# A change to a kernel

A Trainium2 kernel in raw Bass. Each change is traced through the code before it is run; then its result is given, and at the end why.

## The inputs

The reference program's inputs, by name, type and shape:

~~~text
x: float32 [32, 100, 128]
ctx_1024: float32 [32, 1444, 128]
mask_Bx1xSxS2_ik1: int32 [32, 1, 100, 1444]
mask_BxSxS2_ik1: int32 [32, 100, 1444]
mask_B_ik0: int32 [32]
g_xattn: float32 [4]
g_ffn: float32 [4]
L0_xattn_Wq: float32 [128, 128]
L0_xattn_bq: float32 [128]
L0_xattn_Wk: float32 [128, 128]
L0_xattn_bk: float32 [128]
L0_xattn_Wv: float32 [128, 128]
L0_xattn_bv: float32 [128]
L0_xattn_Wo: float32 [128, 128]
L0_xattn_bo: float32 [128]
L0_ffn_router_w: float32 [8, 128]
L0_ffn_rg: float32 [8, 128, 512]
L0_ffn_ru: float32 [8, 128, 512]
L0_ffn_rd: float32 [8, 512, 128]
L0_ffn_sg: float32 [128, 1024]
L0_ffn_su: float32 [128, 1024]
L0_ffn_sd: float32 [1024, 128]
L1_xattn_W_v: float32 [8, 8]
L1_xattn_W_o: float32 [128, 128]
L1_ffn_gw: float32 [128, 32]
L1_ffn_gb: float32 [32]
L1_ffn_w1: float32 [32, 128, 64]
L1_ffn_b1: float32 [32, 64]
L1_ffn_w3: float32 [32, 128, 64]
L1_ffn_b3: float32 [32, 64]
L1_ffn_w2: float32 [32, 64, 128]
L1_ffn_b2: float32 [32, 128]
L1_ffn_sw1: float32 [128, 128]
L1_ffn_sb1: float32 [128]
L1_ffn_sw3: float32 [128, 128]
L1_ffn_sb3: float32 [128]
L1_ffn_sw2: float32 [128, 128]
L1_ffn_sb2: float32 [128]
L2_xattn_Wq: float32 [128, 128]
L2_xattn_bq: float32 [128]
L2_xattn_Wk: float32 [128, 128]
L2_xattn_bk: float32 [128]
L2_xattn_Wv: float32 [128, 128]
L2_xattn_bv: float32 [128]
L2_xattn_ln_gamma: float32 [128]
L2_xattn_ln_beta: float32 [128]
L2_ffn_router_w: float32 [8, 128]
L2_ffn_gate_w: float32 [8, 352, 128]
L2_ffn_up_w: float32 [8, 352, 128]
L2_ffn_down_w: float32 [8, 128, 352]
L3_xattn_Wq: float32 [128, 128]
L3_xattn_Wk: float32 [128, 128]
L3_xattn_Wv: float32 [128, 128]
L3_xattn_Wo: float32 [128, 128]
L3_ffn_W_r: float32 [128, 128]
L3_ffn_W_k: float32 [128, 128]
L3_ffn_W_v: float32 [128, 128]
L3_ffn_mu_r: float32 [128]
L3_ffn_mu_k: float32 [128]
~~~

## The kernel

This version passes the check below. Parts that the changes do not touch are left out, as marked.

~~~python
import numpy as np
from contextlib import ExitStack
import concourse.bass as bass
from concourse import mybir
F32 = mybir.dt.float32
F32R = mybir.dt.float32r
BF16 = mybir.dt.bfloat16
I32 = mybir.dt.int32
ALU = mybir.AluOpType
ACT = mybir.ActivationFunctionType
AX = mybir.AxisListType
B = 32
S = 100
D = 128
# ... lines 15 to 17 left out
GROUPS = 4
HALF = HEADS // 2
KT = -(-KEYS // D)
LAST = KEYS - (KT - 1) * D
# ... lines 22 to 24 left out
BLK = 4
TOK = BLK * S
NBLK = B // BLK
FAR = -1.0e30
def bc(ap, axis, n):
    ap = ap.unsqueeze(axis)
    shape = list(ap.shape)
    shape[axis] = n
    return ap.broadcast_to(shape)
def needed(value):
    return not isinstance(value, int) or value > 0
# ... lines 36 to 39 left out
        self.nc, self.ctx, self.prefix, self.sems = nc, ctx, prefix, []
        ctx.callback(self.clear)
    def sb(self, name, shape, dt=F32):
        return self.ctx.enter_context(self.nc.sbuf_tensor(f"{self.prefix}_{name}", shape, dt))
    def ps(self, name, shape, dt=F32):
        return self.ctx.enter_context(self.nc.psum_tensor(f"{self.prefix}_{name}", shape, dt))
    def sem(self, name):
        self.sems.append(self.nc.alloc_semaphore(f"{self.prefix}_{name}"))
        return self.sems[-1]
# ... lines 49 to 51 left out
            def _(pool):
                self.nc.clear_and_free_semaphores(self.sems)
# ... lines 54 to 84 left out
        st = m.sb("stats", [S, B, 6])
        mean = m.sb("mean", [S, B])
        rstd = m.sb("rstd", [S, B])
        tmp = m.sb("tmp", [S, 4, B])
        xn = m.sb("xn", [S, 2, BLK, D])
        pt = [m.ps(f"pt{i}", [D, TOK]) for i in range(2)]
        dve_step = m.sem("dve_step")
        var_ready = m.sem("var_ready")
        root_ready = m.sem("root_ready")
        xn_ready = m.sem("xn_ready")
        turned = m.sem("turned")
        stored = m.sem("stored")
        block = ctx.enter_context(nc.Block())
# ... lines 98 to 100 left out
            def step(ins):
                steps[0] += 1
                ins.then_inc(dve_step, 1)
                dve.wait_ge(dve_step, steps[0])
# ... lines 105 to 118 left out
        def _(act):
            act.wait_ge(var_ready, 1)
            nc.scalar.activation(tmp[:, 3, :], tmp[:, 0, :], ACT.Sqrt).then_inc(root_ready, 1)
            with act.Fori(0, NBLK // 2) as n:
                for p in range(2):
                    act.wait_ge(turned, n * 2 * BLK + (p + 3) * BLK)
                    nc.scalar.activation(xnT[:, bass.ds((n * 2 + p) * TOK, TOK)], pt[p][:, :],
                                         ACT.Copy).then_inc(stored, 1)
# ... lines 127 to 139 left out
def attention_phase(nc, name, x, xnT, ident, w, dram, scale, gate, mask=None, lens=None):
    with ExitStack() as ctx:
        m = Memory(nc, ctx, name)
        sb, ps, sem = m.sb, m.ps, m.sem
# ... lines 144 to 171 left out
        NP = 4
# ... lines 173 to 206 left out
        weights_in = sem("weights_in")
# ... lines 208 to 222 left out
        dve_step = sem("dve_step")
# ... lines 224 to 229 left out
        block = ctx.enter_context(nc.Block())
# ... lines 231 to 510 left out
            def step(ins):
                steps["at"] += 1
                ins.then_inc(dve_step, 1)
                dve.wait_ge(dve_step, steps["at"])
# ... lines 515 to 673 left out
        def _(pe):
# ... lines 675 to 770 left out
            def concat_turn(b):
                to = ring("concat", b)
                pe.wait_ge(norm_ready, b + 1)
                pe.transpose(to[:, 0:S], concat[:, :], ident[0:S, 0:S]).then_inc(mx_full, 1)
# ... lines 775 to 824 left out
                    if u == V01_AT and b + 1 < B:
                        v_proj("v01", b + 1)
                    if u == V2_AT and b + 1 < B:
                        v_proj("v2", b + 1)
                    if u == K0_AT and b + 2 < B:
                        k_proj("k0", b + 2)
                    if u == K12_AT and b + 2 < B:
                        k_proj("k12", b + 2)
            pv_mm(B - 1, UNITS - 2)
            pv_mm(B - 1, UNITS - 1)
# ... lines 835 to 841 stand in the diff
Y_AT = LAG + 1
def ffn_phase(nc, name, x, ident, w, kind, gate, scratch):
    E = {"capacity": 8, "groups": 32, "first": 8}[kind]
    shared = {"capacity": 8, "groups": 1, "first": 0}[kind]
    routed = {"capacity": 32, "groups": 16, "first": 22}[kind]
    C = shared + routed
    NW = {"capacity": 8, "groups": 16, "first": 22}[kind]
    with ExitStack() as ctx:
        m = Memory(nc, ctx, name)
        sb, ps, sem = m.sb, m.ps, m.sem
        wg_lo, wg_hi = sb("wg_lo", [D, C, D], F32R), sb("wg_hi", [D, C, D], F32R)
        wu_lo, wu_hi = sb("wu_lo", [D, C, D], F32R), sb("wu_hi", [D, C, D], F32R)
        whole = sb("whole", [D, 2, 3, GROUP, D])
        wd_lo, wd_hi = sb("wd_lo", [D, C, D], F32R), sb("wd_hi", [D, C, D], F32R)
        router = sb("router", [D, E])
        before_ = sb("before", [S, S])
        lower = sb("lower", [S, 8, 8])
        rev = sb("rev", [S, E])
        PARTS = [(c, min(C, c + GROUP)) for c in range(0, C, GROUP)]
# ... lines 861 to 873 left out
        st = sb("stats", [S, B, 6])
        mean = sb("mean", [S, B])
        rstd = sb("rstd", [S, B])
        rms = sb("rms", [S, B])
        tmp = sb("tmp", [S, 4, B])
        xn = sb("xn", [S, BLK, D])
        xT = sb("xT", [D, TOK])
        xh, xl = sb("xh", [D, 2, TOK], F32R), sb("xl", [D, 2, TOK], F32R)
        prob = sb("prob", [S, BLK, E])
        expo = sb("expo", [S, BLK, E])
        masked = sb("masked", [S, BLK, E])
        hit = sb("hit", [S, BLK, E])
        key = sb("key", [S, BLK, E])
        chosen = sb("chosen", [S, BLK, E])
        weight = sb("weight", [S, BLK, E])
        col = sb("col", [S, 8, BLK])
        duel = sb("duel", [S, BLK, 8, 8])
        tie = sb("tie", [S, BLK, 8, 8])
        rank = sb("rank", [S, BLK, 8])
        pairs = sb("pairs", [S, BLK * 8, 6])
        group = sb("group", [S, BLK, 8])
        seen = sb("seen", [S, BLK + 1, 8])
        ones = sb("ones", [S, S])
        wT = sb("wT", [E, 2, TOK])
        wb = sb("wb", [D, 2, NW, TOK])
        NH = 4
        gs = sb("gs", [D, 2, TOK])
        hb = sb("hb", [D, NH + C % 2, TOK])
        hh, hl = sb("hh", [D, 2, TOK], F32R), sb("hl", [D, 2, TOK], F32R)
        yT = sb("yT", [D, TOK])
        p_g = [ps(f"g{i}", [D, 512]) for i in range(2)]
        p_u = [ps(f"u{i}", [D, 512]) for i in range(2)]
        p_y = ps("y", [D, 512])
        p_t = ps("t", [D, 512])
        p_r = ps("r", [D, 512])
        p_w = ps("w", [D, 512])
        passed = sem("passed_sp")
        weights_in = sem("weights_in")
        part_in = [sem(f"part_in{i}") for i in range(2)]
        rounded, w_split, xh_ready, xl_ready = sem("rounded"), sem("w_split"), sem("xh_ready"), sem("xl_ready")
        dve_step = sem("dve_step")
        var_ready, root_ready = sem("var_ready"), sem("root_ready")
        xn_ready, xn_turned, xT_ready = sem("xn_ready"), sem("xn_turned"), sem("xT_ready")
        logits_ready, shifted_ready, expo_ready = sem("logits_ready"), sem("shifted_ready"), sem("expo_ready")
        chosen_ready, place_ready, weight_ready = sem("chosen_ready"), sem("place_ready"), sem("weight_ready")
        w_turned, wT_ready, wT_out, wb_in = sem("w_turned"), sem("wT_ready"), sem("wT_out"), sem("wb_in")
        gu_ready, silu_ready, h_ready, hw_ready, down_done = (sem("gu_ready"), sem("silu_ready"), sem("h_ready"),
                                                             sem("hw_ready"), sem("down_done"))
        hh_ready, hl_ready = sem("hh_ready"), sem("hl_ready")
        yT_ready, y_turned, x_done = sem("yT_ready"), sem("y_turned"), sem("x_done")
        block = ctx.enter_context(nc.Block())
# ... lines 925 to 968 left out
            def part_load(p):
                c0, c1 = PARTS[p]
                if needed(3 * (p - 1)):
                    sp.wait_ge(w_split, 3 * (p - 1))
                for k, key_ in enumerate(("wg", "wu", "wd")):
                    sp.dma_start(whole[:, p % 2, k, 0:c1 - c0, :], w[key_][:, c0:c1, :]).then_inc(part_in[p % 2], 16)
# ... lines 975 to 1040 left out
            def round_weights(p):
                act.wait_ge(part_in[p % 2], 48 * (p // 2 + 1))
                c0, c1 = PARTS[p]
                act.activation(wg_hi[:, c0:c1, :], whole[:, p % 2, 0, 0:c1 - c0, :], ACT.Copy).then_inc(rounded, 1)
                act.activation(wu_hi[:, c0:c1, :], whole[:, p % 2, 1, 0:c1 - c0, :], ACT.Copy).then_inc(rounded, 1)
                act.activation(wd_hi[:, c0:c1, :], whole[:, p % 2, 2, 0:c1 - c0, :], ACT.Copy).then_inc(rounded, 1)
# ... lines 1047 to 1054 left out
            def result(n):
                act.wait_ge(down_done, C * num(n) + C)
                if needed(num(n)):
                    act.wait_ge(y_turned, num(n))
                act.activation(yT[:, :], p_y[:, 0:TOK], ACT.Identity, bias=bshared[:, 0:1] if biased else 0.0).then_inc(yT_ready, 1)
            def silu(n, c):
                act.wait_ge(gu_ready, C * num(n) + c + 1)
                if needed(C * num(n) + (c - 1 if c >= 2 else 0)):
                    act.wait_ge(h_ready, C * num(n) + (c - 1 if c >= 2 else 0))
                act.activation(gs[:, c % 2, :], p_g[c % 2][:, 0:TOK], ACT.Silu,
                               bias=bg[:, c:c + 1] if biased else 0.0).then_inc(silu_ready, 1)
# ... lines 1066 to 1090 left out
            def step(ins):
                steps["at"] += 1
                ins.then_inc(dve_step, 1)
                dve.wait_ge(dve_step, steps["loop"] + steps["at"])
# ... lines 1095 to 1207 left out
            def split_weights(p):
                c0, c1 = PARTS[p]
                for k, (low, upper) in enumerate(((wg_lo, wg_hi), (wu_lo, wu_hi), (wd_lo, wd_hi))):
                    dve.wait_ge(rounded, 3 * p + k + 1)
                    nc.vector.tensor_tensor(low[:, c0:c1, :], whole[:, p % 2, k, 0:c1 - c0, :],
                                            upper[:, c0:c1, :].bitcast(F32), ALU.subtract).then_inc(w_split, 1)
# ... lines 1214 to 1227 left out
            def hidden_low(n, c):
                dve.wait_ge(hh_ready, C * num(n) + c + 1)
                nc.vector.tensor_tensor(hl[:, half(n, c), :], hb[:, slot(n, c), :], hh[:, half(n, c), :].bitcast(F32),
                                        ALU.subtract).then_inc(hl_ready, 1)
# ... lines 1232 to 1267 left out
        def _(pe):
            pe.wait_ge(weights_in, LOADED)
            def prepare(n, part):
                if part == 0:
                    for j in range(BLK):
                        pe.wait_ge(xn_ready, BLK * num(n) + j + 1)
                        ins = pe.transpose(p_t[:, j * S:(j + 1) * S], xn[:, j, :], ident[0:S, 0:S])
                    ins.then_inc(xn_turned, 1)
                if part == 1:
                    pe.wait_ge(xT_ready, num(n) + 1)
# ... lines 1278 to 1282 left out
                    ins.then_inc(logits_ready, 1)
                if part == 2 and kind == "capacity":
                    pe.wait_ge(chosen_ready, num(n) + 1)
                    place = p_r[0:S, 256:256 + BLK * E]
                    pe.matmul(place, before_[:, :], chosen[:, :, :].rearrange("p b e -> p (b e)"), start=True, stop=False)
                    pe.matmul(place, ones[:, :], seen[:, 0:BLK, :].rearrange("p b e -> p (b e)"), start=False,
                              stop=True).then_inc(place_ready, 1)
# ... lines 1290 to 1298 left out
            def product(out_, hi, lo, upper, lower_, start=True, stop=True):
                pe.matmul(out_, lo, upper, start=start, stop=False)
                pe.matmul(out_, hi, lower_, start=False, stop=False)
                return pe.matmul(out_, hi, upper, start=False, stop=stop)
            def gate_up(n, c):
                if c == 0:
                    pe.wait_ge(xl_ready, num(n) + 1)
                if opening(n) and c % GROUP == 0:
                    pe.wait_ge(w_split, 3 * (c // GROUP) + 3)
                before = C * num(n) + (c - 1 if c >= 2 else 0)
                if needed(before):
                    pe.wait_ge(silu_ready, before)
                product(p_g[c % 2][:, 0:TOK], wg_hi[:, c, :], wg_lo[:, c, :], xh[:, par(n), :], xl[:, par(n), :])
                if needed(before):
                    pe.wait_ge(h_ready, before)
                product(p_u[c % 2][:, 0:TOK], wu_hi[:, c, :], wu_lo[:, c, :], xh[:, par(n), :], xl[:, par(n), :]).then_inc(gu_ready, 1)
            def down(n, c):
                if c == 0:
                    if needed(num(n)):
                        pe.wait_ge(yT_ready, num(n))
                if c == 1 and biased:
                    pe.matmul(p_y[:, 0:TOK], bd[:, :], wT[:, par(n), :], start=False, stop=False)
                pe.wait_ge(hl_ready, C * num(n) + c + 1)
                product(p_y[:, 0:TOK], wd_hi[:, c, :], wd_lo[:, c, :], hh[:, half(n, c), :], hl[:, half(n, c), :],
                        start=(c == 0), stop=(c == C - 1)).then_inc(down_done, 1)
            def y_turn(n, last):
                pe.wait_ge(yT_ready, num(n) + 1)
                pe.wait_ge(wT_ready, num(n) + (1 if last else 2))
                for j in range(BLK):
                    ins = pe.transpose(p_w[0:S, j * D:(j + 1) * D], yT[:, j * S:(j + 1) * S], ident[:, :])
                ins.then_inc(y_turned, 1)
            def iteration(n, more):
                for c in range(C):
# ... lines 1332 to 1334 left out
                        prepare(nxt(n, 1), AT["pe"].index(c))
                    gate_up(n, c)
                    if c >= LAG or not opening(n):
                        down(*earlier(n, c, LAG))
                if not more:
                    for c in range(C - LAG, C):
                        down(n, c)
                    y_turn(n, True)
            def prologue(n):
# ... lines 1344 to 1349 stand in the diff
        m = Memory(nc, ctx, name)
        sb, ps, sem = m.sb, m.ps, m.sem
        wq, wkT, wv = sb("wq", [D, D]), sb("wkT", [D, D]), sb("wv", [D, D])
        bq, bk, bv = sb("bq", [D, 1]), sb("bk", [D, 1]), sb("bv", [S, D])
        gamma, beta = sb("gamma", [S, D]), sb("beta", [S, D])
        loads = [(wq[:, :], w["wq"]), (wkT[:, :], w["wkT"]), (wv[:, :], w["wv"]), (bq[:, :], w["bq"]), (bk[:, :], w["bk"]),
                 (bv[:, :], w["bv"].partition_broadcast(S)), (gamma[:, :], w["gamma"].partition_broadcast(S)),
                 (beta[:, :], w["beta"].partition_broadcast(S))]
        LOADED = 16 * len(loads)
        ctxT = sb("ctxT", [D, 2, KEYS])
# ... lines 1360 to 1375 left out
        st = sb("stats", [S, B, 6])
        mean, rstd, tmp = sb("mean", [S, B]), sb("rstd", [S, B]), sb("tmp", [S, 4, B])
        p_s = [ps(f"scores{i}", [S, 512]) for i in range(NCH)]
        p_t = [ps(f"turned{i}", [D, 512]) for i in range(2)]
# ... lines 1380 to 1383 left out
        weights_in = sem("weights_in")
# ... lines 1385 to 1390 left out
        turned, turned_out, pv_done, oT_ready = sem("turned"), sem("turned_out"), sem("pv_done"), sem("oT_ready")
        wv_done, con_ready, dve_step = sem("wv_done"), sem("con_ready"), sem("dve_step")
        var_ready, root_ready = sem("var_ready"), sem("root_ready")
        normed, scaled, shifted = sem("normed"), sem("scaled"), sem("shifted")
        block = ctx.enter_context(nc.Block())
# ... lines 1396 to 1406 left out
        def _(sp):
            for dst, src in loads:
                sp.dma_start(dst, src).then_inc(weights_in, 16)
# ... lines 1410 to 1500 left out
            def step(ins):
                steps["at"] += 1
                ins.then_inc(dve_step, 1)
                dve.wait_ge(dve_step, steps["loop"] + steps["at"])
# ... lines 1505 to 1662 left out
def channel_mix_phase(nc, name, x, xnT, ident, w, gate):
    with ExitStack() as ctx:
        m = Memory(nc, ctx, name)
        sb, ps, sem = m.sb, m.ps, m.sem
# ... lines 1667 to 1677 left out
        p_y = [ps(f"y{i}", [S, 512]) for i in range(2)]
        weights_in = sem("weights_in")
        rest_ready, old_ready, mix_ready = sem("rest_ready"), sem("old_ready"), sem("mix_ready")
        rk_done, gate_ready, pos_ready, act_ready = sem("rk_done"), sem("gate_ready"), sem("pos_ready"), sem("act_ready")
        v_done, y_ready, turned, x_done, zeroed = sem("v_done"), sem("y_ready"), sem("turned"), sem("x_done"), sem("zeroed")
        block = ctx.enter_context(nc.Block())
# ... lines 1684 to 1692 left out
        def _(sp):
            for dst, src in loads:
                sp.dma_start(dst, src).then_inc(weights_in, 16)
        @block.gpsimd
        def _(pool):
            pool.memset(old[:, :, :, :, 0:1], 0.0).then_inc(zeroed, 1)
            pool.wait_ge(weights_in, 16 * len(loads))
            pool.tensor_scalar(rest[:, :], mu[:, :], -1.0, 1.0, ALU.mult, ALU.add).then_inc(rest_ready, 1)
# ... lines 1701 to 1738 left out
            def product(n):
                dve.wait_ge(gate_ready, num(n) + 1)
                dve.wait_ge(v_done, num(n) + 1)
                if needed(num(n) - 1):
                    dve.wait_ge(turned, num(n) - 1)
                nc.vector.tensor_tensor(y[:, par(n), :], p_v[par(n)][:, 0:TOK], gated[:, par(n), :], ALU.mult).then_inc(y_ready, 1)
# ... lines 1745 to 1764 left out
        def _(pe):
# ... lines 1766 to 1772 left out
            def value(n):
# ... lines 1774 to 1776 left out
                pe.matmul(p_v[par(n)][:, 0:TOK], wv[:, :], pos[:, par(n), :], start=True, stop=True).then_inc(v_done, 1)
            def turn(n):
                pe.wait_ge(y_ready, num(n) + 1)
                if needed(num(n) - 1):
                    pe.wait_ge(x_done, num(n) - 1)
                for j in range(BLK):
                    ins = pe.transpose(p_y[par(n)][:, j * D:(j + 1) * D], y[:, par(n), j * S:(j + 1) * S], ident[:, :])
                ins.then_inc(turned, 1)
            pe.wait_ge(weights_in, 16 * len(loads))
# ... lines 1786 to 1800 left out
def setup_phase(nc, A, x, ident, gates):
    with ExitStack() as ctx:
# ... lines 1803 to 1806 left out
        block = ctx.enter_context(nc.Block())
        @block.sync
        def _(sp):
            sp.dma_start(x[:, :, :], A["x"]).then_inc(loaded, 16)
            sp.dma_start(ident[:, :], A["ident"]).then_inc(loaded, 16)
            sp.dma_start(g[:, :], A["gates"].partition_broadcast(D)).then_inc(loaded, 16)
            sp.wait_ge(loaded, 48)
        @block.scalar
        def _(act):
            act.wait_ge(loaded, 48)
            nc.scalar.activation(gates[:, :], g[:, :], ACT.Tanh).then_inc(done, 1)
def store_phase(nc, x, out):
    with ExitStack() as ctx:
        stored = ctx.enter_context(nc.semaphore("x_stored"))
        block = ctx.enter_context(nc.Block())
        @block.sync
        def _(sp):
            sp.dma_start(out, x[:, :, :]).then_inc(stored, 16)
            sp.wait_ge(stored, 16)
def flamingo_kernel(nc, A, out):
    with ExitStack() as ctx:
        x = ctx.enter_context(nc.sbuf_tensor("x_res", [S, B, D], F32))
        ident = ctx.enter_context(nc.sbuf_tensor("ident", [D, D], F32))
        gates = ctx.enter_context(nc.sbuf_tensor("gates", [D, 8], F32))
        setup_phase(nc, A, x, ident, gates)
        dram = {"ctxT": A["ctxT"]}
        with nc.sbuf_tensor("xnT_a0", [D, B * S], F32) as xnT:
            layernorm_transposed(nc, "ln_a0", x, xnT, ident)
            w = {k: A["a0_" + k] for k in ("wq", "wk", "wv", "wo", "bq", "bk", "bv", "bo")} | {"blk": A["blk"]}
            attention_phase(nc, "a0", x, xnT, ident, w, dram, DK ** -0.5, gates[0:S, 0:1])
        scratch = [nc.dram_tensor(f"weights_by_token{i}", [32, TOK], F32, kind="Internal").ap() for i in range(2)]
        def ffn(name, kind, layer):
            keys = ("wg", "wu", "wd", "router") + (("bg", "bu", "bd", "bshared", "brouter") if kind == "groups" else ())
# ... lines 1840 to 1846 stand in the diff
            attention_phase(nc, "a1", x, xnT, ident, w, dram, D ** -0.5, gates[0:S, 1:2], mask=(A["mask1"], A["mask1T"]))
        ffn("f1", "groups", 1)
        with nc.sbuf_tensor("xnT_a2", [D, B * S], F32) as xnT:
            layernorm_transposed(nc, "ln_a2", x, xnT, ident)
            w = {k: A["a2_" + k] for k in ("wq", "wkT", "wv", "bq", "bk", "bv", "gamma", "beta")}
            wide_attention_phase(nc, "a2", x, xnT, ident, w, dram | {"mask2": A["mask2"], "ctxn": A["ctxn"]}, gates[0:S, 2:3])
        ffn("f2", "first", 2)
        with nc.sbuf_tensor("xnT_a3", [D, B * S], F32) as xnT:
            layernorm_transposed(nc, "ln_a3", x, xnT, ident)
            w = {k: A["a3_" + k] for k in ("wq", "wk", "wv", "wo")} | {k: A[k] for k in ("blk", "keyno", "iota")}
            attention_phase(nc, "a3", x, xnT, ident, w, dram, DK ** -0.5, gates[0:S, 3:4], lens=A["lens"])
        with nc.sbuf_tensor("xnT_f3", [D, B * S], F32) as xnT:
# ... lines 1859 to 1862 left out
def host_layout(np, inp):
# ... lines 1864 to 1869 left out
    rows = np.arange(D)
    L["blk"] = np.concatenate([(rows[:, None] % 32 // DK == np.arange(4)), (rows[:, None] % 16 == np.arange(HEADS))],
                              axis=1).astype(np.float32)
# ... lines 1873 to 1894 left out
    def first(w):
        return w.reshape(D, -1, D)
# ... lines 1897 to 1937 left out
~~~

## The check

Each version is built for the chip and then run in the instruction-level simulator with its race detector on. The run must end, and the outputs must be finite and agree with the reference within bounds. A version can fail by a data race, a semaphore race, a deadlock, NaN or inf, wrong values, a read of memory that it has not written, or a refusal by the build. The simulator fills memory that was never written with NaN and refuses most reads of bytes that still belong to an earlier tile.

## Change 1, to the kernel above

~~~diff
--- before.py
+++ after.py
@@ -835,7 +835,6 @@
             out_turn(B - 1)
             concat_turn(B - 1)
             out_proj(B - 1)
-CAPACITY = int(1.25 * B * S / 8)
 GROUP = 2
 SPLIT_LAG = 2
 LAG = 3
@@ -1344,6 +1343,537 @@
                 for part in range(4):
                     prepare(n, part)
             all_blocks(pe, prologue, iteration)
+CAPACITY = int(1.25 * B * S / 8)
+SLOT = CAPACITY // 4
+ROW = 132
+FULL = 1 << 20
+QUARTERS = 4
+QB = B // QUARTERS
+def dispatched_ffn_phase(nc, name, x, ident, w, gate, rows_by_slot, rows_by_token):
+    E = 8
+    SHARED, OWN = 8, 4
+    PART = 2
+    AHEAD = 3
+    SPLIT_LAG, DOWN_LAG, Y_LAG, TURN_LAG = 2, 3, 4, 5
+    dense = SHARED * NBLK
+    TILES = dense + OWN * E
+    RINGS = SHARED + OWN * AHEAD
+    LOADS = 2
+    U32 = mybir.dt.uint32
+    with ExitStack() as ctx:
+        m = Memory(nc, ctx, name)
+        sb, ps, sem = m.sb, m.ps, m.sem
+        wg_lo, wg_hi = sb("wg_lo", [D, RINGS, D], F32R), sb("wg_hi", [D, RINGS, D], F32R)
+        wu_lo, wu_hi = sb("wu_lo", [D, RINGS, D], F32R), sb("wu_hi", [D, RINGS, D], F32R)
+        wd_lo, wd_hi = sb("wd_lo", [D, RINGS, D], F32R), sb("wd_hi", [D, RINGS, D], F32R)
+        whole = sb("whole", [D, 2, 3, PART, D])
+        router = sb("router", [D, E])
+        before_ = sb("before", [S, S])
+        lower = sb("lower", [S, 8, 8])
+        st = sb("stats", [S, B, 6])
+        mean = sb("mean", [S, B])
+        rstd = sb("rstd", [S, B])
+        rms = sb("rms", [S, B])
+        tmp = sb("tmp", [S, 4, B])
+        rows = sb("rows", [S, B * 2 * ROW])
+        sent = rows[:, :].rearrange("p (b k r) -> p b k r", b=B, k=2)
+        back = rows[:, 0:2 * B * D].rearrange("p (k r) -> p k r", k=2)
+        xT = sb("xT", [D, 2, TOK])
+        xh, xl = sb("xh", [D, NBLK, TOK], F32R), sb("xl", [D, NBLK, TOK], F32R)
+        prob = sb("prob", [S, QB, E])
+        expo = sb("expo", [S, QB, E])
+        col = sb("col", [S, 3, QB])
+        duel = sb("duel", [S, QB, E, E])
+        tie = sb("tie", [S, QB, E, E])
+        rank = sb("rank", [S, QB, E])
+        pick = sb("pick", [S, 2, QB, E])
+        picked = sb("picked", [S, 2, QB, E])
+        chosen = sb("chosen", [S, QB, E])
+        carry = sb("carry", [S, E])
+        count = sb("count", [S, E])
+        limit = sb("limit", [S, E])
+        late = sb("late", [S, QB, E])
+        place = sb("place", [S, QB, E])
+        slot_f = sb("slot_f", [S, 2, QB])
+        slots = sb("slots", [S, QUARTERS, 2, QB], U32)
+        pair = sb("pair", [S, 2, QB])
+        ones = sb("ones", [S, S])
+        blank = sb("blank", [SLOT, ROW])
+        zero = sb("zero", [S, D])
+        got = sb("got", [SLOT, 3, 4, ROW])
+        gh, gl = sb("gh", [D, 2, CAPACITY], F32R), sb("gl", [D, 2, CAPACITY], F32R)
+        NH = 4
+        gs = sb("gs", [D, 2, CAPACITY])
+        hb = sb("hb", [D, NH, CAPACITY])
+        hh, hl = sb("hh", [D, 2, CAPACITY], F32R), sb("hl", [D, 2, CAPACITY], F32R)
+        yT = sb("yT", [D, CAPACITY])
+        yg = sb("yg", [SLOT, 2, 4, D])
+        p_g = [ps(f"g{i}", [D, 512]) for i in range(2)]
+        p_u = [ps(f"u{i}", [D, 512]) for i in range(2)]
+        p_y = ps("y", [D, 512])
+        p_t = ps("t", [D, 512])
+        p_r = ps("r", [S, 512])
+        p_w = ps("w", [D, 512])
+        weights_in = sem("weights_in")
+        part_in = [sem(f"part_in{i}") for i in range(2)]
+        blank_made, inited = sem("blank_made"), sem("inited")
+        consts_made = sem("consts_made")
+        rounded, w_split = sem("rounded"), sem("w_split")
+        dve_step = sem("dve_step")
+        var_ready, root_ready = sem("var_ready"), sem("root_ready")
+        xn_ready, copied, turned = sem("xn_ready"), sem("copied"), sem("turned")
+        xT_ready, xh_ready, xl_ready = sem("xT_ready"), sem("xh_ready"), sem("xl_ready")
+        logits_ready, shifted_ready, expo_ready = sem("logits_ready"), sem("shifted_ready"), sem("expo_ready")
+        chosen_ready, place_ready, slots_ready = sem("chosen_ready"), sem("place_ready"), sem("slots_ready")
+        sent_in = sem("sent_in")
+        got_in = [sem(f"got_in{i}") for i in range(3)]
+        gu_ready, silu_ready, h_ready, down_done = sem("gu_ready"), sem("silu_ready"), sem("h_ready"), sem("down_done")
+        hh_ready, hl_ready = sem("hh_ready"), sem("hl_ready")
+        yT_ready, y_turned, y_done = sem("yT_ready"), sem("y_turned"), sem("y_done")
+        put = [sem(f"put{i}") for i in range(3)]
+        back_in = [sem(f"back_in{i}") for i in range(QUARTERS)]
+        block = ctx.enter_context(nc.Block())
+        groups = NBLK + E
+        def group(g):
+            return g // SHARED if g < dense else NBLK + (g - dense) // OWN
+        def width(mth):
+            return TOK if mth < NBLK else CAPACITY
+        def final(mth):
+            return SHARED * (mth + 1) - 1 if mth < NBLK else dense + OWN * (mth - NBLK + 1) - 1
+        def first(g):
+            return g % SHARED == 0 if g < dense else (g - dense) % OWN == 0
+        def weights_of(g):
+            if g < dense:
+                return g % SHARED
+            return SHARED + (g - dense) % (OWN * AHEAD)
+        def ended(g):
+            if 0 <= g < TILES and final(group(g)) == g:
+                return group(g)
+            return None
+        shared_parts = SHARED // PART
+        PARTS = (SHARED + OWN * E) // PART
+        def part_home(p):
+            if p < shared_parts:
+                return PART * p
+            return SHARED + PART * ((p - shared_parts) % (OWN * AHEAD // PART))
+        def part_of(g):
+            if g < SHARED:
+                return g // PART if g % PART == 0 else None
+            if g >= dense and (g - dense) % PART == 0:
+                return shared_parts + (g - dense) // PART
+            return None
+        per = OWN // PART
+        part_at = {}
+        for p in range(1, shared_parts):
+            part_at[PART * (p - 1)] = p
+        for p in range(shared_parts, PARTS):
+            e, half = divmod(p - shared_parts, per)
+            if e < AHEAD:
+                part_at[dense // 2 + 4 * (p - shared_parts)] = p
+            else:
+                part_at[dense + OWN * (e - 2) + 2 + 2 * half] = p
+        def x_splits(mth):
+            if mth < NBLK:
+                return xh[:, mth, :], xl[:, mth, :]
+            return gh[:, mth % 2, :], gl[:, mth % 2, :]
+        turn_at = {dense: NBLK}
+        for e in range(1, E):
+            turn_at[dense + OWN * (e - 1) + 1] = NBLK + e
+        split_at = {dense: NBLK}
+        low_at = {dense: NBLK}
+        for e in range(1, E):
+            split_at[dense + OWN * (e - 1) + 2] = NBLK + e
+            low_at[dense + OWN * (e - 1) + 3] = NBLK + e
+        xn_at, logits_at = {}, {}
+        for n in range(2, NBLK):
+            at = SHARED * (n // 2 - 1) + 4 * (n % 2)
+            xn_at[at] = n
+            turn_at[at + 1] = n
+            split_at[at + 2] = n
+            logits_at[at + 3] = n
+            low_at[at + 3] = n
+        rank_at, expo_at, choose_at, place_at, slots_at = {}, {}, {}, {}, {}
+        for q in range(QUARTERS):
+            rank_at[SHARED * q + 1] = q
+            expo_at[SHARED * q + 2] = q
+            choose_at[SHARED * q + 3] = q
+            place_at[SHARED * q + 6] = q
+            slots_at[SHARED * (q + 1)] = q
+        @block.sync
+        def _(sp):
+            def part_load(p):
+                if needed(3 * (p - 1)):
+                    sp.wait_ge(w_split, 3 * (p - 1))
+                for k, key in enumerate(("wg", "wu", "wd")):
+                    sp.dma_start(whole[:, p % 2, k, :, :], w[key][:, PART * p:PART * (p + 1), :]).then_inc(part_in[p % 2], 16)
+            sp.dma_start(router[:, :], w["router"]).then_inc(weights_in, 16)
+            part_load(0)
+            part_load(1)
+            sp.dma_start(before_[:, :], w["before"]).then_inc(weights_in, 16)
+            sp.dma_start(lower[:, :, :], w["lower"].partition_broadcast(S)).then_inc(weights_in, 16)
+            sp.wait_ge(blank_made, 1)
+            sp.dma_start(rows_by_slot.rearrange("(a p) r -> p a r", p=SLOT), bc(blank[:, :], 1, 4 * E)).then_inc(inited, 16)
+            sp.wait_ge(blank_made, 2)
+            for k in range(2):
+                sp.dma_start(rows_by_token[k].rearrange("(s b) d -> s b d", b=B), bc(zero[:, :], 1, B)).then_inc(inited, 16)
+            for p in range(2, shared_parts + per * AHEAD):
+                part_load(p)
+            def slots_load(e):
+                if e >= 3:
+                    sp.wait_ge(put[e % 3], 64 * (e // 3))
+                sp.dma_start(got[:, e % 3, :, :],
+                             rows_by_slot[e * CAPACITY:(e + 1) * CAPACITY].rearrange("(j p) r -> p j r", p=SLOT)
+                             ).then_inc(got_in[e % 3], 16)
+            sp.wait_ge(sent_in, 16 * 2 * B)
+            for e in range(3):
+                slots_load(e)
+            for e in range(AHEAD, E):
+                for half in range(per):
+                    part_load(shared_parts + per * e + half)
+                slots_load(e)
+            for i in range(3):
+                sp.wait_ge(put[i], 64 * len(range(i, E, 3)))
+            for q in range(QUARTERS):
+                for k in range(2):
+                    sp.dma_start(back[:, k, q * QB * D:(q + 1) * QB * D],
+                                 rows_by_token[k].rearrange("(s b) d -> s (b d)", b=B)[:, q * QB * D:(q + 1) * QB * D]
+                                 ).then_inc(back_in[q], 16)
+            for q in range(QUARTERS):
+                sp.wait_ge(back_in[q], 32)
+        @block.gpsimd
+        def _(pool):
+            pool.memset(blank[:, 0:D + 1], 0.0).then_inc(consts_made, 1)
+            pool.memset(blank[:, D + 1:ROW].bitcast(U32), FULL).then_inc(consts_made, 1)
+            pool.wait_ge(consts_made, 2)
+            pool.sem_inc(blank_made, 1)
+            pool.memset(zero[:, :], 0.0).then_inc(blank_made, 1)
+            pool.iota(limit[:, :], [[CAPACITY, E]], base=CAPACITY, channel_multiplier=0,
+                      allow_small_or_imprecise_dtypes=True).then_inc(consts_made, 1)
+            pool.iota(carry[:, :], [[CAPACITY // S, E]], base=0, channel_multiplier=0,
+                      allow_small_or_imprecise_dtypes=True).then_inc(consts_made, 1)
+            pool.memset(ones[:, :], 1.0).then_inc(consts_made, 1)
+            for k in range(2):
+                pool.iota(sent[:, :, k, D + 1:ROW].bitcast(U32), [[1, B], [0, ROW - D - 1]], base=B * S * k,
+                          channel_multiplier=B).then_inc(consts_made, 1)
+            pool.wait_ge(consts_made, 7)
+            pool.wait_ge(inited, 48)
+            for q in range(QUARTERS):
+                pool.wait_ge(copied, 2 * q + 2)
+                pool.wait_ge(slots_ready, q + 1)
+                for k in range(2):
+                    for j in range(QB):
+                        pool.indirect_dma_start(rows_by_slot, bass.IndirectOffsetOnAxis(ap=slots[:, q, k, j:j + 1], axis=0),
+                                                sent[:, q * QB + j, k, :], None, bounds_check=E * CAPACITY - 1,
+                                                oob_is_err=False).then_inc(sent_in, 16)
+            for e in range(E):
+                pool.wait_ge(y_done, NBLK + e + 1)
+                for j in range(4):
+                    pool.indirect_dma_start(rows_by_token.rearrange("k t d -> (k t) d"),
+                                            bass.IndirectOffsetOnAxis(ap=got[:, e % 3, j, D + 1:D + 2].bitcast(U32), axis=0),
+                                            yg[:, e % 2, j, :], None, bounds_check=2 * B * S - 1,
+                                            oob_is_err=False).then_inc(put[e % 3], 16)
+        @block.scalar
+        def _(act):
+            act.wait_ge(var_ready, 1)
+            act.activation(tmp[:, 3, :], tmp[:, 0, :], ACT.Sqrt).then_inc(root_ready, 1)
+            act.wait_ge(var_ready, 2)
+            act.activation(tmp[:, 3, :], tmp[:, 0, :], ACT.Sqrt).then_inc(root_ready, 1)
+            def split_x(mth):
+                act.wait_ge(turned, mth + 1)
+                if mth < NBLK:
+                    if mth >= 2:
+                        act.wait_ge(logits_ready, mth - 1)
+                        act.wait_ge(xl_ready, mth - 1)
+                    act.activation(xT[:, mth % 2, :], p_t[:, 0:TOK], ACT.Copy).then_inc(xT_ready, 1)
+                elif mth >= NBLK + 2:
+                    act.wait_ge(gu_ready, final(mth - 2) + 1)
+                act.activation(x_splits(mth)[0], p_t[:, 0:width(mth)], ACT.Copy).then_inc(xh_ready, 1)
+            def copy_rows(n):
+                act.wait_ge(xn_ready, BLK * (n + 1))
+                act.activation(sent[:, BLK * n:BLK * (n + 1), 1, 0:D], sent[:, BLK * n:BLK * (n + 1), 0, 0:D],
+                               ACT.Copy).then_inc(copied, 1)
+            def exponent(q):
+                act.wait_ge(shifted_ready, q + 1)
+                act.activation(expo[:, :, :], prob[:, :, :], ACT.Exp).then_inc(expo_ready, 1)
+            def round_weights(p):
+                act.wait_ge(part_in[p % 2], 48 * (p // 2 + 1))
+                e = (p - shared_parts) // per
+                if e >= AHEAD:
+                    act.wait_ge(down_done, dense + OWN * (e - AHEAD) + PART * ((p - shared_parts) % per + 1))
+                at = part_home(p)
+                act.activation(wg_hi[:, at:at + PART, :], whole[:, p % 2, 0, :, :], ACT.Copy).then_inc(rounded, 1)
+                act.activation(wu_hi[:, at:at + PART, :], whole[:, p % 2, 1, :, :], ACT.Copy).then_inc(rounded, 1)
+                act.activation(wd_hi[:, at:at + PART, :], whole[:, p % 2, 2, :, :], ACT.Copy).then_inc(rounded, 1)
+            def round_hidden(g):
+                n = width(group(g))
+                act.wait_ge(h_ready, g + 1)
+                if needed(g - 1):
+                    act.wait_ge(down_done, g - 1)
+                act.activation(hh[:, g % 2, 0:n], hb[:, g % NH, 0:n], ACT.Copy).then_inc(hh_ready, 1)
+            def result(mth):
+                act.wait_ge(down_done, final(mth) + 1)
+                if needed(mth):
+                    act.wait_ge(y_turned, mth)
+                act.activation(yT[:, 0:width(mth)], p_y[:, 0:width(mth)], ACT.Copy).then_inc(yT_ready, 1)
+            def silu(g):
+                n = width(group(g))
+                act.wait_ge(gu_ready, g + 1)
+                if needed(g - 1):
+                    act.wait_ge(h_ready, g - 1)
+                act.activation(gs[:, g % 2, 0:n], p_g[g % 2][:, 0:n], ACT.Silu).then_inc(silu_ready, 1)
+            split_x(0)
+            round_weights(0)
+            split_x(1)
+            copy_rows(0)
+            copy_rows(1)
+            for g in range(TILES):
+                if g in split_at:
+                    split_x(split_at[g])
+                    if split_at[g] < NBLK:
+                        copy_rows(split_at[g])
+                if g in expo_at:
+                    exponent(expo_at[g])
+                if g in part_at:
+                    round_weights(part_at[g])
+                if g >= SPLIT_LAG:
+                    round_hidden(g - SPLIT_LAG)
+                if ended(g - Y_LAG) is not None:
+                    result(ended(g - Y_LAG))
+                silu(g)
+            for g in range(TILES - SPLIT_LAG, TILES):
+                round_hidden(g)
+            result(groups - 1)
+        @block.vector
+        def _(dve):
+            steps = {"at": 0}
+            def mark(ins):
+                steps["at"] += 1
+                ins.then_inc(dve_step, 1)
+            def step(ins):
+                mark(ins)
+                dve.wait_ge(dve_step, steps["at"])
+            for b in range(B):
+                mark(nc.vector.bn_stats(st[:, b, :], x[:, b, :]))
+            dve.wait_ge(dve_step, B)
+            rstd_steps(nc, dve, step, st, mean[:, :], rstd[:, :], tmp, var_ready, root_ready, 1e-5)
+            eps = 1.1920929e-07
+            t, v = tmp[:, 1, :], tmp[:, 0, :]
+            step(nc.vector.tensor_scalar(t, v, -1e-5, None, ALU.add))
+            step(nc.vector.tensor_tensor(t, t, rstd[:, :], ALU.mult))
+            step(nc.vector.tensor_tensor(t, t, rstd[:, :], ALU.mult))
+            nc.vector.tensor_scalar(v, t, eps, None, ALU.add).then_inc(var_ready, 1)
+            def normalise(n):
+                for j in range(BLK):
+                    b = n * BLK + j
+                    nc.vector.tensor_scalar(sent[:, b, 0, 0:D], x[:, b, :], mean[:, b:b + 1], rstd[:, b:b + 1],
+                                            ALU.subtract, ALU.mult).then_inc(xn_ready, 1)
+            normalise(0)
+            normalise(1)
+            dve.wait_ge(root_ready, 2)
+            step(nc.vector.reciprocal(rms[:, :], tmp[:, 3, :]))
+            step(nc.vector.tensor_tensor(t, rms[:, :], rms[:, :], ALU.mult))
+            step(nc.vector.tensor_tensor(t, t, v, ALU.mult))
+            step(nc.vector.tensor_scalar(t, t, -0.5, 1.5, ALU.mult, ALU.add))
+            step(nc.vector.tensor_tensor(rms[:, :], rms[:, :], t, ALU.mult))
+            def low_x(mth):
+                dve.wait_ge(xh_ready, mth + 1)
+                hi, lo = x_splits(mth)
+                src = xT[:, mth % 2, :] if mth < NBLK else p_t[:, 0:CAPACITY]
+                nc.vector.tensor_tensor(lo, src, hi.bitcast(F32), ALU.subtract).then_inc(xl_ready, 1)
+            def softmax_start(q):
+                dve.wait_ge(logits_ready, 2 * q + 2)
+                logits = p_r[:, q * QB * E:(q + 1) * QB * E].rearrange("p (b e) -> p b e", b=QB)
+                step(nc.vector.tensor_tensor(prob[:, :, :], logits, bc(rms[:, q * QB:(q + 1) * QB], 2, E), ALU.mult))
+                step(nc.vector.tensor_reduce(col[:, 0, :], prob[:, :, :], AX.X, ALU.max))
+                nc.vector.tensor_tensor(prob[:, :, :], prob[:, :, :], bc(col[:, 0, :], 2, E),
+                                        ALU.subtract).then_inc(shifted_ready, 1)
+            def choose(q):
+                dve.wait_ge(expo_ready, q + 1)
+                step(nc.vector.tensor_reduce(col[:, 1, :], expo[:, :, :], AX.X, ALU.add))
+                step(nc.vector.reciprocal(col[:, 2, :], col[:, 1, :]))
+                step(nc.vector.tensor_tensor(prob[:, :, :], expo[:, :, :], bc(col[:, 2, :], 2, E), ALU.mult))
+                mine, others = bc(prob[:, :, :], 3, E), bc(prob[:, :, :], 2, E)
+                mark(nc.vector.tensor_tensor(duel[:, :, :, :], others, mine, ALU.is_gt))
+                step(nc.vector.tensor_tensor(tie[:, :, :, :], others, mine, ALU.is_equal))
+                step(nc.vector.tensor_tensor(tie[:, :, :, :], tie[:, :, :, :], bc(lower[:, :, :], 1, QB), ALU.mult))
+                step(nc.vector.tensor_tensor(duel[:, :, :, :], duel[:, :, :, :], tie[:, :, :, :], ALU.add))
+                step(nc.vector.tensor_reduce(rank[:, :, :], duel[:, :, :, :], AX.X, ALU.add))
+                if q > 0:
+                    dve.wait_ge(place_ready, q)
+                nc.vector.tensor_scalar(chosen[:, :, :], rank[:, :, :], 2.0, None, ALU.is_lt).then_inc(chosen_ready, 1)
+                for k in range(2):
+                    mark(nc.vector.tensor_scalar(pick[:, k, :, :], rank[:, :, :], float(k), None, ALU.is_equal))
+                dve.wait_ge(dve_step, steps["at"])
+            def slots_of(q):
+                dve.wait_ge(place_ready, q + 1)
+                dve.wait_ge(logits_ready, min(NBLK, 2 * q + 4))
+                at = p_r[:, 256 + q * QB * E:256 + (q + 1) * QB * E].rearrange("p (b e) -> p b e", b=QB)
+                mark(nc.vector.tensor_reduce(count[:, :], chosen[:, :, :].rearrange("p b e -> p e b"), AX.X, ALU.add))
+                step(nc.vector.tensor_tensor(late[:, :, :], at, bc(limit[:, :], 1, QB), ALU.is_ge))
+                mark(nc.vector.tensor_tensor(carry[:, :], carry[:, :], count[:, :], ALU.add))
+                step(nc.vector.scalar_tensor_tensor(place[:, :, :], late[:, :, :], float(FULL), at, ALU.mult, ALU.add))
+                step(nc.vector.tensor_tensor(picked[:, :, :, :], pick[:, :, :, :], bc(place[:, :, :], 1, 2), ALU.mult))
+                step(nc.vector.tensor_reduce(slot_f[:, :, :], picked[:, :, :, :], AX.X, ALU.add))
+                mark(nc.vector.tensor_copy(slots[:, q, :, :], slot_f[:, :, :]))
+                step(nc.vector.tensor_tensor(picked[:, :, :, :], pick[:, :, :, :], bc(prob[:, :, :], 1, 2), ALU.mult))
+                step(nc.vector.tensor_reduce(pair[:, :, :], picked[:, :, :, :], AX.X, ALU.add))
+                step(nc.vector.tensor_tensor(col[:, 1, :], pair[:, 0, :], pair[:, 1, :], ALU.add))
+                step(nc.vector.reciprocal(col[:, 2, :], col[:, 1, :]))
+                nc.vector.tensor_tensor(sent[:, q * QB:(q + 1) * QB, :, D].rearrange("p b k -> p k b"), pair[:, :, :],
+                                        bc(col[:, 2, :], 1, 2), ALU.mult).then_inc(slots_ready, 1)
+            def split_weights(p):
+                at = part_home(p)
+                for k, (low, upper) in enumerate(((wg_lo, wg_hi), (wu_lo, wu_hi), (wd_lo, wd_hi))):
+                    dve.wait_ge(rounded, 3 * p + k + 1)
+                    nc.vector.tensor_tensor(low[:, at:at + PART, :], whole[:, p % 2, k, :, :],
+                                            upper[:, at:at + PART, :].bitcast(F32), ALU.subtract).then_inc(w_split, 1)
+            def hidden(g):
+                n = width(group(g))
+                dve.wait_ge(silu_ready, g + 1)
+                if needed(g - NH + 1):
+                    dve.wait_ge(hl_ready, g - NH + 1)
+                nc.vector.tensor_tensor(hb[:, g % NH, 0:n], p_u[g % 2][:, 0:n], gs[:, g % 2, 0:n], ALU.mult).then_inc(h_ready, 1)
+            def hidden_low(g):
+                n = width(group(g))
+                dve.wait_ge(hh_ready, g + 1)
+                nc.vector.tensor_tensor(hl[:, g % 2, 0:n], hb[:, g % NH, 0:n], hh[:, g % 2, 0:n].bitcast(F32),
+                                        ALU.subtract).then_inc(hl_ready, 1)
+            def finish(mth):
+                dve.wait_ge(y_turned, mth + 1)
+                if mth < NBLK:
+                    at = x[:, BLK * mth:BLK * (mth + 1), :].rearrange("p b d -> p (b d)")
+                    nc.vector.scalar_tensor_tensor(at, p_w[0:S, :], gate, at, ALU.mult, ALU.add).then_inc(y_done, 1)
+                    return
+                e = mth - NBLK
+                if e >= 2:
+                    dve.wait_ge(put[(e - 2) % 3], 64 * ((e - 2) // 3 + 1))
+                nc.vector.tensor_tensor(yg[:, e % 2, :, :], p_w[0:SLOT, :].rearrange("p (j d) -> p j d", j=4),
+                                        got[:, e % 3, :, D:D + 1].broadcast_to([SLOT, 4, D]), ALU.mult).then_inc(y_done, 1)
+            low_x(0)
+            split_weights(0)
+            low_x(1)
+            dve.wait_ge(weights_in, 48)
+            dve.wait_ge(consts_made, 7)
+            for g in range(TILES):
+                if g in xn_at:
+                    normalise(xn_at[g])
+                if g in low_at:
+                    low_x(low_at[g])
+                if g in slots_at:
+                    slots_of(slots_at[g])
+                if g in rank_at:
+                    softmax_start(rank_at[g])
+                if g in choose_at:
+                    choose(choose_at[g])
+                if g in part_at:
+                    split_weights(part_at[g])
+                if g >= SPLIT_LAG:
+                    hidden_low(g - SPLIT_LAG)
+                hidden(g)
+                if ended(g - TURN_LAG) is not None:
+                    finish(ended(g - TURN_LAG))
+            for g in range(TILES - SPLIT_LAG, TILES):
+                hidden_low(g)
+            finish(groups - 2)
+            finish(groups - 1)
+            for q in range(QUARTERS):
+                dve.wait_ge(back_in[q], 32)
+                at = x[:, q * QB:(q + 1) * QB, :].rearrange("p b d -> p (b d)")
+                for k in range(2):
+                    step(nc.vector.scalar_tensor_tensor(at, back[:, k, q * QB * D:(q + 1) * QB * D], gate, at, ALU.mult, ALU.add))
+        @block.tensor
+        def _(pe):
+            def turn(mth):
+                if needed(mth):
+                    pe.wait_ge(xh_ready, mth)
+                if mth > NBLK:
+                    pe.wait_ge(xl_ready, mth)
+                if mth < NBLK:
+                    for j in range(BLK):
+                        pe.wait_ge(xn_ready, BLK * mth + j + 1)
+                        ins = pe.transpose(p_t[:, j * S:(j + 1) * S], sent[:, BLK * mth + j, 0, 0:D], ident[0:S, 0:S])
+                else:
+                    e = mth - NBLK
+                    pe.wait_ge(got_in[e % 3], 16 * (e // 3 + 1))
+                    for j in range(4):
+                        ins = pe.transpose(p_t[:, j * SLOT:(j + 1) * SLOT], got[:, e % 3, j, 0:D], ident[0:SLOT, 0:SLOT])
+                ins.then_inc(turned, 1)
+            def logits(n):
+                pe.wait_ge(xT_ready, n + 1)
+                if n >= 2:
+                    pe.wait_ge(shifted_ready, n // 2)
+                if n >= 4:
+                    pe.wait_ge(slots_ready, n // 2 - 1)
+                for j in range(BLK):
+                    ins = pe.matmul(p_r[:, (n * BLK + j) * E:(n * BLK + j + 1) * E], xT[:, n % 2, j * S:(j + 1) * S], router[:, :],
+                                    start=True, stop=True)
+                ins.then_inc(logits_ready, 1)
+            def place_of(q):
+                pe.wait_ge(chosen_ready, q + 1)
+                base = 256 + q * QB * E
+                pe.matmul(p_r[:, base:base + QB * E], before_[:, :], chosen[:, :, :].rearrange("p b e -> p (b e)"),
+                          start=True, stop=False)
+                for j in range(1, QB):
+                    pe.matmul(p_r[:, base + j * E:base + QB * E], ones[:, :],
+                              chosen[:, 0:QB - j, :].rearrange("p b e -> p (b e)"), start=False, stop=False)
+                pe.matmul(p_r[:, base:base + QB * E].rearrange("p (b e) -> p b e", b=QB), ones[:, :],
+                          bc(carry[:, :], 1, QB), start=False, stop=True).then_inc(place_ready, 1)
+            def product(out_, hi, lo, upper, lower_, start=True, stop=True):
+                pe.matmul(out_, lo, upper, start=start, stop=False)
+                pe.matmul(out_, hi, lower_, start=False, stop=False)
+                return pe.matmul(out_, hi, upper, start=False, stop=stop)
+            def gate_up(g):
+                mth, at = group(g), weights_of(g)
+                n = width(mth)
+                up, low = x_splits(mth)
+                if first(g):
+                    pe.wait_ge(xl_ready, mth + 1)
+                if part_of(g) is not None:
+                    pe.wait_ge(w_split, 3 * part_of(g) + 3)
+                if needed(g - 1):
+                    pe.wait_ge(silu_ready, g - 1)
+                product(p_g[g % 2][:, 0:n], wg_hi[:, at, :], wg_lo[:, at, :], up, low)
+                if needed(g - 1):
+                    pe.wait_ge(h_ready, g - 1)
+                product(p_u[g % 2][:, 0:n], wu_hi[:, at, :], wu_lo[:, at, :], up, low).then_inc(gu_ready, 1)
+            def down(g):
+                mth, at = group(g), weights_of(g)
+                n = width(mth)
+                if first(g) and needed(mth):
+                    pe.wait_ge(yT_ready, mth)
+                pe.wait_ge(hl_ready, g + 1)
+                product(p_y[:, 0:n], wd_hi[:, at, :], wd_lo[:, at, :], hh[:, g % 2, 0:n], hl[:, g % 2, 0:n],
+                        start=first(g), stop=(final(mth) == g)).then_inc(down_done, 1)
+            def y_turn(mth):
+                pe.wait_ge(yT_ready, mth + 1)
+                if needed(mth):
+                    pe.wait_ge(y_done, mth)
+                n = S if mth < NBLK else SLOT
+                for j in range(4):
+                    ins = pe.transpose(p_w[0:n, j * D:(j + 1) * D], yT[:, j * n:(j + 1) * n], ident[:, :])
+                ins.then_inc(y_turned, 1)
+            turn(0)
+            turn(1)
+            pe.wait_ge(weights_in, 48)
+            logits(0)
+            logits(1)
+            pe.wait_ge(consts_made, 7)
+            for g in range(TILES):
+                if ended(g - TURN_LAG) is not None:
+                    y_turn(ended(g - TURN_LAG))
+                if g in turn_at:
+                    turn(turn_at[g])
+                if g in logits_at:
+                    logits(logits_at[g])
+                if g in place_at:
+                    place_of(place_at[g])
+                gate_up(g)
+                if g >= DOWN_LAG:
+                    down(g - DOWN_LAG)
+            for g in range(TILES - DOWN_LAG, TILES):
+                down(g)
+            y_turn(groups - 2)
+            y_turn(groups - 1)
 def wide_attention_phase(nc, name, x, xnT, ident, w, dram, gate):
     SCALE = D ** -0.5
     with ExitStack() as ctx:
@@ -1840,7 +2370,10 @@
             w = {k: A[f"{name}_{k}"] for k in keys} | {k: A[k] for k in ("before", "lower", "rev" + ("32" if kind == "groups" else "8"))}
             w["rev"] = w["rev32" if kind == "groups" else "rev8"]
             ffn_phase(nc, name, x, ident, w, kind, gates[0:S, 4 + layer:5 + layer], scratch)
-        ffn("f0", "capacity", 0)
+        rows_by_slot = nc.dram_tensor("rows_by_slot", [8 * CAPACITY, ROW], F32, kind="Internal").ap()
+        rows_by_token = nc.dram_tensor("rows_by_token", [2, B * S, D], F32, kind="Internal").ap()
+        w = {k: A[f"f0_{k}"] for k in ("wg", "wu", "wd", "router")} | {k: A[k] for k in ("before", "lower")}
+        dispatched_ffn_phase(nc, "f0", x, ident, w, gates[0:S, 4:5], rows_by_slot, rows_by_token)
         with nc.sbuf_tensor("xnT_a1", [D, B * S], F32) as xnT:
             layernorm_transposed(nc, "ln_a1", x, xnT, ident)
             w = {k: A["a1_" + k] for k in ("wq", "wk", "wv", "wo")} | {"blk": A["blk"]}
~~~

### Trace

1. The hunks.
   - Hunk 1 removes `CAPACITY` above `ffn_phase`.
   - Hunk 2 restores it at module level and adds `SLOT`=125, `ROW`=132, `QB`=8 and `dispatched_ffn_phase`. The phase has new SBUF buffers, eight PSUM tensors, about 45 semaphores and five engine programs.
   - Hunk 3 adds DRAM `rows_by_slot` [4000,132] and `rows_by_token` [2,3200,128], and replaces `ffn("f0", ...)`.

2. Constants. CAPACITY=int(500.0)=500, TOK=400, NBLK=8, dense=64, TILES=96, RINGS=20, groups=16, PARTS=20. Moving `CAPACITY` is harmless: functions look it up at call time.

3. Space.
   - Six weight buffers of 10240 B give 61440, `whole` 6144, `rows` 33792, `xh`/`xl` 25600 and `xT` 3200.
   - `got` is 6336, `gh`/`gl` 8000, `gs` 4000, `hb` 8000, `hh`/`hl` 8000, `yT` 2000 and `yg` 4096. The small ones come to about 11 KB.
   - That is about 181.6 KB; with `x_res` and `ident` it is about 198.6 KB, against about 212,800 B. It fits with over 14 KB to spare.
   - PSUM: g2, u2, y, t, r, w make eight banks.

4. Start on Pool. `consts_made` receives 2+1+1+1+2=7, matching the waits for 7. `blank_made` reaches 1 after both blank memsets, then 2 with `zero`. `inited` gets 16+32=48, and Pool waits for 48 before any scatter, so blanking precedes scattering. `blank` columns 0..128 and 129..131 are both written.

5. Router bank `p_r`: can TensorE write while VectorE reads? The Trainium skill's PSUM page makes that a collision, even at other columns.
   - `softmax_start(0)` (g=1) waits for `logits_ready` 2; `logits(2)` (g=3) waits for `shifted_ready` 1.
   - `slots_of(0)` (g=8) waits for place 1 and logits min(8,4)=4; `logits(4)` (g=11) waits for `shifted_ready` 2 and `slots_ready` 1.
   - Middle: `slots_of(1)` (g=16) waits for logits 6; `logits(6)` (g=19) waits for `slots_ready` 2.
   - Last: `slots_of(2)` (g=24) waits for 8; `place_of(3)` (g=30) waits for `chosen_ready` 4, after `softmax_start(3)`.
   Each pair is ordered.

6. Accumulation bits. `place_of` opens with `start=True` over all 64 columns, and the later matmuls use `start=False` inside them. Logits cannot interleave on the same in-order engine. Matmuls with start on the logits clear bits only, so finished sums stay.

7. Slot arithmetic. `carry` starts at 5e per partition; `ones` sums 100 partitions to 500e. `limit` is 500(e+1). The `ones` matmul for j adds earlier batches of the quarter, and `carry` adds earlier quarters. Late places add 2^20, below 2^24, and exceed bound 3999. `count` reads `chosen` before `choose(q+1)` rewrites it, and `place_ready` q+1 precedes the `carry` write. `chosen_ready` orders that write before the next `place_of`. Kept indices are unique, as the DMA page demands for a scatter.

8. Token index. The iota gives `B*s + b + 3200k`, and the views `(s b)` and `(k t)` agree. Unused slots carry FULL, above 6399, and are dropped. The bits are written by Pool before its wait for 7.

9. Scatter inputs. `copied` 2q+2 covers both row blocks of quarter q and, through `xn_ready`, the k=0 rows. `slots_ready` follows steps that cover `slots`, `pair` and column D. 64 DMAs times 16 equals 1024=`16 * 2 * B`. SP waits for the whole count, so intermediate fills cannot matter.

10. `p_t` and splits. `turn(mth)` waits for `xh_ready` mth. For dense tiles `low_x` reads `xT`, and above NBLK the extra `xl_ready` covers its read of `p_t`. `xT` reuse waits for `logits_ready` and `xl_ready` mth-1. `gh` reuse at mth=10 waits for `gu_ready` 68=`final(8)+1`.

11. Weights ring. p=10 goes home to 8, as p=4 did. It waits for `down_done` 66, tiles 64 and 65; `down(65)` sits at PE trip 68, before ACT trip 70. p=19 waits for 64+16+4=84 at trip 88; `down(83)` is at 86. Gate_up of tile 76 waits for part 10 and `w_split` 33. The staging half is reloaded only at `3 * (p - 1)`, so `part_in` totals cannot be filled early.

12. Tile rings. `hb` slot g%4 waits for `hl_ready` g-3. `hh` waits for `down_done` g-1, `gs` for `h_ready` g-1, `p_g` for `silu_ready` g-1 and `p_u` for `h_ready` g-1. Each covers the last reader.

13. Does the expert loop deadlock?
   - `turn(11)` at g=73 needs `slots_load(3)`, which waits for `put[0]` 64, hence `y_done` 9.
   - `y_turn(8)` is at PE g=72 and `finish(8)` at DVE g=72, after `split_weights(11)`. SP issued part 11 before `slots_load(3)`.
   - Part 12, queued behind that load, is wanted only at g=74.
   - Next, `slots_load(4)` needs `finish(9)` at 76; part 13 (g=76) precedes it in the SP queue, and `turn(12)` is at 77.
   - Last, `slots_load(7)` waits for `put[1]` 128, expert 4, finished at g=88; parts 18 and 19 go ahead, and `turn(15)` is at 89.
   No cycle.

14. Tail. `result(14)` is at g=95 and `down(92)` at g=95 waits for yT 15. `result(15)` waits for `y_turned` 15, from `y_turn(14)` after `down(95)`. `finish(14)` and `finish(15)` match the two tail turns.

15. `yg` and `got`. `finish` of e=2 waits for `put[0]` 64 before overwriting `yg[0]`; e=7 waits for `put[2]` 128. `got` is reused only after its scatter, which followed the PE and DVE reads. SP's last waits on `put` are 192, 192 and 128, matching 3, 3 and 2 experts.

16. `back` aliases `rows`. SP has waited for `sent_in` and all `put`. The PE turns precede `place_ready` and thereby `slots_ready`, so no reader is left. 8192 columns fit in 8448. The final updates of `x` read what `finish(7)` wrote; PE's wait for `y_done` before later `y_turned` orders it.

17. Operands. Pool touches no PSUM; each VectorE instruction takes one PSUM input; transposes and matmul outputs stay within 512 columns. The gather weights are normalised over both picks before capacity drops. The omitted lines of `ffn_phase` would show whether the reference does the same, so that stays a residual risk. So do the builder's acceptance of the uint32 iota and `sem_inc`.

18. Weighing. No fault was found. The riskiest new access is the reload of `rows` as `back` and of `got`, closed by `sp.wait_ge(sent_in, 16 * 2 * B)` and `sp.wait_ge(put[e % 3], 64 * (e // 3))`. The forecast is a pass.

Verdict before the run: it passes the check (chance of passing: 77 in 100).

### Result

The version passed the check. It also gave the right result on a Trainium2 chip.

## Why change 1 passed

A near version failed with a data race:

~~~text
PsumBankConflict: PSUM bank conflict (core 0): PE WRITE(f0_r) and the earlier DVE READ(f0_r) both use PSUM bank 6, partitions 0-31, and nothing orders them: the earlier instruction is DVE instruction #2171 and engine PE is only synchronized with DVE instructions through #2170.
Prior Instruction I-21433 : DVE TensorTensor wait:S[f0_logits_ready]>=2 out=[dt.float32@f0_prob_set:[[64, 100], [1, 64]]] in=[dt.float32@f0_r_set:[[512, 100], [1, 64]], dt.float32@f0_rms_set:[[32, 100], [1, 8], [0, 8]]] op=AluOpType.mult  update:S[f0_dve_step]++1
[cut]
~~~

From that version to this one:

~~~diff
--- before.py
+++ after.py
@@ -1707,4 +1707,5 @@
             def slots_of(q):
                 dve.wait_ge(place_ready, q + 1)
+                dve.wait_ge(logits_ready, min(NBLK, 2 * q + 4))
                 at = p_r[:, 256 + q * QB * E:256 + (q + 1) * QB * E].rearrange("p (b e) -> p b e", b=QB)
                 mark(nc.vector.tensor_reduce(count[:, :], chosen[:, :, :].rearrange("p b e -> p e b"), AX.X, ALU.add))
@@ -1774,4 +1775,5 @@
             for g in range(TILES - SPLIT_LAG, TILES):
                 hidden_low(g)
+            finish(groups - 2)
             finish(groups - 1)
             for q in range(QUARTERS):
@@ -1799,4 +1801,8 @@
             def logits(n):
                 pe.wait_ge(xT_ready, n + 1)
+                if n >= 2:
+                    pe.wait_ge(shifted_ready, n // 2)
+                if n >= 4:
+                    pe.wait_ge(slots_ready, n // 2 - 1)
                 for j in range(BLK):
                     ins = pe.matmul(p_r[:, (n * BLK + j) * E:(n * BLK + j + 1) * E], xT[:, n % 2, j * S:(j + 1) * S], router[:, :],
@@ -1867,4 +1873,5 @@
             for g in range(TILES - DOWN_LAG, TILES):
                 down(g)
+            y_turn(groups - 2)
             y_turn(groups - 1)
 def wide_attention_phase(nc, name, x, xnT, ident, w, dram, gate):
~~~

`p_r` is a single PSUM bank. TensorE writes logits and places into it while VectorE reads earlier results. Column ranges do not separate them: the Trainium skill's PSUM page makes two engines on the same bank and quadrant a collision.

In the near version `logits(n)` waited only for `xT_ready`. The message names the read: `f0_prob` from 64 columns of `f0_r` under `f0_logits_ready>=2`, which is `softmax_start(0)`. It is DVE #2171, and PE was synchronized only through #2170. The write is likely `logits(2)`, at g=3 two trips later; the message does not name that call.

Here `pe.wait_ge(shifted_ready, n // 2)` holds `logits(2)` and `logits(3)` until the subtraction after that read. For n>=4, `pe.wait_ge(slots_ready, n // 2 - 1)` covers the `slots_of` reads as well.

The opposite direction is `slots_of(0)` at g=8. PE issues `place_of(0)` at g=6 and `logits(3)` at g=7, so `place_ready` by itself does not cover that write. `dve.wait_ge(logits_ready, min(NBLK, 2 * q + 4))` demands 4, and `logits(4)` needs `slots_ready` 1, so TensorE stays off the bank. That second pair alone was not run. The chip run also gave the right result.

The trace in hindsight. The forecast was right. Step 5 decided it: it asked about the bank and not the columns, and followed `shifted_ready`, `slots_ready` and `logits_ready` through first, middle and last quarters. Step 18 ranked the `rows` and `got` reuse as riskiest, while the near version broke on the bank of step 5; the trace had closed both. Step 17 left three doubts open: weight normalisation, resting on left-out lines, and the builder's acceptance of the uint32 iota and of `sem_inc`. The pass settles all three for this check.

To carry over. When a new phase packs several small matmul results into one PSUM bank, check every TensorE write against every VectorE read of the same bank and quadrant in both directions, whatever the columns, and find what orders each pair (here a semaphore wait).
